# A change to a kernel

A Trainium2 kernel in raw Bass. Each change is traced through the code before it is run; then its result is given, and at the end why.

## The inputs

From the reference program:

~~~python
kernel_name = 'mk_adaln_ffn_d2_seqx_r4_1f9117'
~~~

The reference program's inputs, by name, type and shape:

~~~text
x: float32 [4, 512, 512]
fside_BxSxS_0: float32 [4, 512, 512]
cond_512: float32 [4, 128]
L0_cond_w: float32 [512]
L0_cond_u: float32 [512]
L0_ffn_gate_up_packed: int32 [2816, 64]
L0_ffn_gate_up_scales: float16 [4, 2816]
L0_ffn_down_packed: int32 [512, 176]
L0_ffn_down_scales: float16 [11, 512]
L1_cond_w: float32 [512]
L1_cond_u: float32 [512]
L1_ffn_ln_gamma: float32 [512]
L1_ffn_ln_beta: float32 [512]
L1_ffn_spline_bases: float32 [64, 8, 16]
L1_ffn_spline_slopes: float32 [64, 8, 16]
L1_ffn_output_scale: float32 [64]
~~~

## The kernel

This version passes the check below. Parts that the changes do not touch are left out, as marked.

~~~python
from contextlib import ExitStack
import concourse.bass as bass
import numpy as np
from concourse import mybir
B, T, C = 4, 512, 512
P = 128
CT = C // P
TC = T // P
NCH = B * TC
INNER = 1408
PAIRS = INNER // P
TD = 128
TILES, SLICE, GRID = 64, 8, 16
CLUSTERS = TILES // 8
FULL = 2
REST = PAIRS - 4 * FULL
WHOLE = 32 * REST
BIG = float(2.0 ** 126)
SEED = float(0x7EF311C3)
E30 = float(np.exp(np.float64(30.0)))
SELECT_AT = 3
UNPACK = (2, 2, 1, 1, 1, 1, 1, 1, 1, 1, 0)
GATHER_AT = 4
IN_DRAM = (0, 1, 2, 3, 4, 5, 6, 7, 12, 13)
CHUNKS = ((0, 2), (2, 4), (4, 8), (8, 12), (12, 16))
BY_ACT = (8, 9, 10, 11)
BY_DVE = (14, 15)
SCAN_AT = (0, 2, 4, 6, 8, 9, 10, 11)
WEIGH_AT = (1, 3, 5, 7, 9, 10, 11, 12)
DIVIDE_AT = (3, 5, 7, 9, 10, 11, 12, 13)
LAST_SCAN_AT = (0, 3, 5, 7)
LAST_WEIGH_AT = (1, 4, 6, 8)
LAST_DIVIDE_AT = (3, 6, 8, 10)
ROUND = float(2 ** 23)
SEED_E = 0.0506
def reciprocal_factors():
    cheb = np.polynomial.chebyshev.Chebyshev([0, 0, 0, 0, 0, 1]).convert(kind=np.polynomial.Polynomial)
    top = float(cheb(1 / SEED_E))
    num = np.array([1.0 if i == 0 else 0.0 for i in range(6)]) - cheb.coef / top / SEED_E ** np.arange(6)
    quot, _ = np.polynomial.polynomial.polydiv(num, np.array([1.0, -1.0]))
    roots = np.polynomial.polynomial.polyroots(quot)
    roots = [r for r in roots if r.imag > 0]
    lead = np.sqrt(quot[4])
    return [(float(np.sqrt(lead)), float(-np.sqrt(lead) * r.real), float(lead * r.imag ** 2)) for r in roots]
def build_program(nc, xT, kT, x, cond, w0, w1, u0, u1, gu_pack, gu_scale, dn_pack, dn_scale,
# ... lines 46 to 48 left out
    ALU, ACT, AX = mybir.AluOpType, mybir.ActivationFunctionType, mybir.AxisListType.X
# ... lines 50 to 53 left out
    shares = []
# ... lines 55 to 62 left out
    with ctx:
        def sb(name, shape, dt):
            return ctx.enter_context(nc.sbuf_tensor(name, shape, dt))
        def sem(name):
            return ctx.enter_context(nc.semaphore(name))
# ... lines 68 to 79 left out
        xf = sb("xf", [P, TC, C], f32)
        E = sb("E", [P, T], f32)
        vs = sb("vs", [P, 2, T], f32)
        ekv = sb("ekv", [P, T], f32)
        EU = sb("EU", [P, 2, T], f32)
        F = sb("F", [P, 2, 2, T], f32)
        G = sb("G", [P, 2, 2, T], f32)
        Tg = sb("Tg", [P, 2, T], f32)
        gam = sb("gam", [P, C], f32)
        bet = sb("bet", [P, C], f32)
# ... lines 90 to 108 left out
        cap = sb("cap", [P, 2, CT, B], f32)
# ... lines 110 to 130 left out
        DN = (FULL + REST) * C
# ... lines 132 to 141 left out
        KNOTS = SLICE * GRID
# ... lines 143 to 153 left out
        ps = ctx.enter_context(nc.psum_tensor("ps", [P, 8, 512], f32))
# ... lines 155 to 180 left out
        SSQ, RS, SUM, NMEAN, VAR, RSTD, VAREPS, SSQEPS, NBIAS = range(9)
        def rev(ap):
            return ap[:, ::-1]
# ... lines 184 to 195 left out
        CODES_GU, CODES_DN = CT, CT + REST + 1
        SPLIT, LOW_PARTS = 5, 5
        def bits(i):
            return unpack[i][2][1].bitcast(u16)
        def value(i):
            return unpack[i][2][1].bitcast(f16)
        def factor(i, scales):
            nt, (_, _, cols), _ = unpack[i]
            if i >= PAIRS + 4:
                return scales[:, cols].rearrange("p (m n) -> p m n", m=nt)
            return scales[:, cols].unsqueeze(1).broadcast_to([P, nt, cols.stop - cols.start])
        def unpack_with(j):
            return list(range(5, PAIRS + 6))[sum(UNPACK[:j]):sum(UNPACK[:j + 1])]
        def mixing(b, i):
            start = CT + 2 * CT * b
            places = (SCAN_AT, WEIGH_AT, DIVIDE_AT) if b < B - 1 else (LAST_SCAN_AT, LAST_WEIGH_AT, LAST_DIVIDE_AT)
            scan, weigh, divide = (start + where.index(i) if i in where else None for where in places)
            cap = start if (b, i) == (0, SCAN_AT[0]) else weigh + 1 if weigh is not None and weigh + 1 < len(steps) else None
            return scan, weigh, divide, cap
        def splits(b, i):
            if i < PAIRS or b == B - 1:
                return []
            ready = {m: max(PAIRS, DIVIDE_AT[CT + m]) for m in range(CT)}
            return [m for m in range(CT) if ready[m] == i]
        def addend(i):
            return q1[:, i, :] if i < CT else Tg[:, i - CT, :]
        def chosen_bank(b):
            half_bank = ps[0:TILES, (5, 5, 6, 0)[b], :].bitcast(bf16)
            return half_bank[:, (b == 1) * TC * P:((b == 1) + 1) * TC * P]
        def score_bank(t):
            bank, c = {NCH - 2: (0, 0), NCH - 1: (Y0, TC)}.get(t, (Y0 + 1, t % TC))
            return ps[:, bank, c * TILES:(c + 1) * TILES]
        def scores(b, lo, hi):
            bank, c = {NCH - 2: (0, 0), NCH - 1: (Y0, TC)}.get(TC * b + lo, (Y0 + 1, lo))
            return ps[:, bank, c * TILES:(c + hi - lo) * TILES].rearrange("p (c t) -> p c t", t=TILES)
        def chunk_of(c):
            return [lo <= c < hi for lo, hi in CHUNKS].index(True)
        signs_bank = ps[:, Y0, :].bitcast(bf16)[:, 0:C]
        def table_bank(i):
            return (5, 6, 1, 2)[i % 4]
        def turn_bank(c):
            return ps[:, c % FB, :]
        def ffn_bank(j, part):
            return ps[:, (2 * j + part) % FB, :]
        def y_bank(c):
            return ps[:, Y0 + c % YB, :]
        block = ctx.enter_context(nc.Block())
        @block.sync
        def _(sp):
            def load_k(n):
                b, m, _ = steps[first_of[n]]
                if n >= 2:
                    sp.wait_ge(s["own_exp_ready"], last_of[n - 2] + 1)
                    sp.wait_ge(s["value_scaled"], n - 1)
                    sp.wait_ge(s["side_capped"], n - 1)
                sp.dma_start(kbuf[:, n % 2, :], kT[m, :, b, :]).then_inc(s["side_loaded_%d" % (n % 2)], 16)
            def load_x(b):
                if b > 0:
                    sp.wait_ge(s["input_low"], 4 * b)
                sp.dma_start(xTb[:, :, :], xT[:, :, b, :].rearrange("m p t -> p m t")).then_inc(s["channels_loaded"], 16)
            load_k(0)
            for l, (wv, uv) in enumerate(((w0, u0), (w1, u1))):
                sp.dma_start(wl[:, l, :], wv).then_inc(s["decay_inputs_loaded"], 16)
                sp.dma_start(ul[:, l, :], uv).then_inc(s["decay_inputs_loaded"], 16)
            sp.dma_start(Tg[:, 1, :], cond.rearrange("(o b) t -> o (b t)", o=1).broadcast_to([P, B * TD])).then_inc(s["decay_inputs_loaded"], 16)
            sp.dma_start(gu_u, gu_pack).then_inc(s["gate_up_codes_loaded"], 16)
            sp.dma_start(gs_h, gu_scale).then_inc(s["gate_up_scales_loaded"], 16)
            load_k(1)
            load_x(0)
            sp.dma_start(dn_u, dn_pack).then_inc(s["down_codes_loaded"], 16)
            sp.dma_start(ds_h, dn_scale).then_inc(s["down_scales_loaded"], 16)
            sp.dma_start(Tg[0:TILES, 0, 0:SLICE * GRID], slopes.rearrange("t j g -> t (j g)")).then_inc(s["late_inputs_loaded"], 16)
            sp.dma_start(gam[:, :], gamma.rearrange("(o n) -> o n", o=1).broadcast_to([P, C])).then_inc(s["late_inputs_loaded"], 16)
            sp.dma_start(bet[:, :], beta.rearrange("(o n) -> o n", o=1).broadcast_to([P, C])).then_inc(s["late_inputs_loaded"], 16)
            sp.dma_start(z[:, 0:TC, :], x[0].rearrange("(c p) n -> p c n", p=P)).then_inc(s["first_rows_loaded"], 16)
            for n in range(2, 6):
                load_k(n)
            load_x(1)
            for n in range(6, 12):
                load_k(n)
            sp.wait_ge(s["weights_low"], PAIRS + 6)
            sp.wait_ge(s["weights_high"], PAIRS + 6)
            for b in range(1, B):
                sp.dma_start(z[:, TC * b:TC * (b + 1), :],
                             x[b].rearrange("(c p) n -> p c n", p=P)).then_inc(s["rows_loaded"], 16)
            for n in range(12, 14):
                load_k(n)
            load_x(2)
            for n in range(14, 22):
                load_k(n)
            load_x(3)
            for n in range(22, 32):
                load_k(n)
            sp.wait_ge(s["quotient_ready"], len(steps))
            sp.dma_start(tab[:, 0:KNOTS], bases.rearrange("t j g -> t (j g)")).then_inc(s["spline_tables_loaded"], 16)
            sp.dma_start(tab[:, KNOTS:], slopes.rearrange("t j g -> t (j g)")).then_inc(s["spline_tables_loaded"], 16)
            sp.dma_start(lookt[:, 2:3], oscale.rearrange("(t a) -> t a", a=1)).then_inc(s["spline_tables_loaded"], 16)
            for c in IN_DRAM:
                sp.wait_ge(s["residual_added"], c + 1)
                sp.dma_start(out[c // TC, (c % TC) * P:(c % TC + 1) * P, :], z[:, c, :]).then_inc(s["early_stored"], 16)
            for n, c in enumerate(BY_ACT + BY_DVE):
                sp.wait_ge(s["dve_finished"], n + 1)
                sp.dma_start(out[c // TC, (c % TC) * P:(c % TC + 1) * P, :], z[:, c, :]).then_inc(s["out_stored"], 16)
            sp.wait_ge(s["out_stored"], 16 * len(BY_ACT + BY_DVE))
            sp.wait_ge(s["out_added"], 16 * len(IN_DRAM))
        @block.gpsimd
        def _(g):
# ... lines 303 to 323 left out
            g.memset(run[:, :, :], BIG).then_inc(s["ranges_started"], 1)
            def exponentials(n):
                g.wait_ge(s["exp_ready"], n + 1)
                g.wait_ge(s["value_scaled"], n + 1)
                if n > 0:
                    g.wait_ge(s["forward_scanned"], 2 * last_of[n - 1] + 2)
                g.tensor_tensor(ekv[:, :], E[:, :], vs[:, n % 2, :], ALU.mult).then_inc(s["exp_value_ready"], 1)
            def seeded(k):
                i = k % 2
                g.wait_ge(s["own_value_ready"], k + 1)
                g.wait_ge(s["backward_scanned"], 2 * k + 2)
                g.tensor_tensor(G[:, i, 1, :], G[:, i, 1, :], F[:, i, 1, :], ALU.add).then_inc(s["numerator_summed"], 1)
                g.wait_ge(s["seed_ready"], k + 1)
                g.tensor_tensor(EU[:, i, :], G[:, i, 0, :], F[:, i, 0, :], ALU.mult).then_inc(s["denominator_seeded"], 1)
                g.wait_ge(s["numerator_summed"], k + 1)
                g.tensor_tensor(G[:, i, 1, :], G[:, i, 1, :], F[:, i, 0, :], ALU.mult).then_inc(s["numerator_seeded"], 1)
            def split_base(b, ms):
                for m in ms:
                    g.wait_ge(s["input_high"], CT * b + m + 1)
                    g.tensor_tensor(base_lo[:, m, :], xTb[:, m, :], base_hi[:, m, :], ALU.subtract).then_inc(s["input_low"], 1)
# ... lines 344 to 357 left out
            def low_part(i, n):
                _, (high, scales, cols), _ = unpack[i]
                cols = slice(cols.start, unpack[i + n - 1][1][2].stop)
                raised = (gs_h if i < PAIRS else ds_h)[:, cols]
                g.wait_ge(s["scales_high"], 1 if i < PAIRS else 2)
                g.tensor_tensor(scales[:, cols], raised, high[:, cols], ALU.subtract).then_inc(s["scales_low"], 1)
            def low_product(i):
                _, (_, scales, _), (_, lo) = unpack[i]
                g.wait_ge(s["weights_high"], i + 1)
                g.wait_ge(s["scales_low"], 1 if i < SPLIT else 2 if i < PAIRS else LOW_PARTS)
                g.tensor_tensor(lo, value(i), factor(i, scales), ALU.mult).then_inc(s["weights_low"], 1)
            exponentials(0)
# ... lines 370 to 390 left out
            low_product(4)
            def rows(t, first=True, second=True, cap=None, weigh=None):
                c, c1 = t % TC, (t - 1) % TC
                if second:
                    g.wait_ge(s["variance_ready"], t)
                    g.tensor_tensor(stat[:, RSTD, c1:c1 + 1], stat[:, VAREPS, c1:c1 + 1], half[:, :], ALU.pow).then_inc(s["variance_root"], 1)
                if first:
                    g.wait_ge(s["y_mean_square"], t + 1)
                    g.tensor_tensor(stat[:, RS, c:c + 1], stat[:, SSQEPS, c:c + 1], half[:, :], ALU.pow).then_inc(s["y_root"], 1)
                if cap is not None:
                    exponentials(shares[cap])
                if second and t < NCH:
                    g.wait_ge(s["normalised"], t)
                    g.tensor_tensor(xf[:, c1, :], xf[:, c1, :], gam[:, :], ALU.mult).then_inc(s["gamma_applied"], 1)
                if weigh is not None:
                    seeded(weigh)
                if first:
                    g.wait_ge(s["mixed_ready"], t + 1)
                    g.tensor_tensor(z[:, t, :], z[:, t, :], xf[:, c, :], ALU.add).then_inc(s["residual_added"], 1)
            def select_slice(b, lo=0, hi=TC):
                g.wait_ge(s["tile_chosen"], b + 1 if lo == 0 else b + 2)
                g.wait_ge(s["beta_applied"], TC * b + hi)
                rows = xf[:, lo:hi, :].rearrange("p c (t j) -> p (c t) j", j=SLICE)
                g.tensor_tensor(rows, rows, onehot[:, TC * b + lo:TC * b + hi, :].rearrange("p c t -> p (c t)").unsqueeze(2)
                                .broadcast_to([P, (hi - lo) * TILES, SLICE]), ALU.mult).then_inc(s["slice_selected"], 1)
            def mix(b, i):
                _, weigh, _, cap = mixing(b, i)
                if cap is not None and i < PAIRS:
                    exponentials(shares[cap])
                if weigh is not None:
                    seeded(weigh)
            def iteration(b, last):
                mix(b, -1)
                for j in range(PAIRS):
                    e = PAIRS * b + j
                    if b > 0 and j == SELECT_AT:
                        select_slice(b - 1)
                    g.wait_ge(s["hidden_high"], e + 1)
                    g.tensor_tensor(h_lo[:, j, :], Tg[:, j % 2, :], h_hi[:, j, :], ALU.subtract).then_inc(s["hidden_low"], 1)
                    if b > 0 and j == 0:
                        rows(TC * b, first=False)
                    if b == 0:
                        for i in unpack_with(j):
                            low_product(i)
                    mix(b, j)
                for c in range(TC):
                    rows(TC * b + c, second=c > 0, cap=mixing(b, PAIRS + c)[3], weigh=mixing(b, PAIRS + c)[1])
            g.wait_ge(s["late_inputs_loaded"], 16 * 3)
            for b in range(B):
                iteration(b, b == B - 1)
            rows(NCH, first=False)
            select_slice(B - 1, 0, 2)
            select_slice(B - 1, 2, 3)
            out_slices = out.rearrange("b t (k j) -> (b t k) j", j=SLICE)
            g.wait_ge(s["slice_places_ready"], 1)
            g.wait_ge(s["early_stored"], 16 * len(IN_DRAM))
            for c in IN_DRAM:
# ... lines 448 to 451 left out
        def _(a):
# ... lines 453 to 458 left out
            def scale_parts(n, scales, high, factor):
                a.wait_ge(s[("gate_up_scales_loaded", "down_scales_loaded")[n]], 16)
                a.activation(scales, scales, ACT.Copy, scale=factor).then_inc(s["scales_raised"], 1)
                a.wait_ge(s["scales_raised"], n + 1)
                a.activation(high, scales, ACT.Copy).then_inc(s["scales_high"], 1)
            def sign_carry(i):
                a.wait_ge(s["code_placed"], CODES_GU if i < PAIRS else CODES_GU + CODES_DN)
                a.activation(bits(i), bits(i), ACT.Copy, bias=float(0x7000)).then_inc(s["sign_carried"], 1)
            def exponentials(n):
                b, m, _ = steps[first_of[n]]
                a.wait_ge(s["side_capped"], n + 1)
                a.activation(E[:, :], E[:, :], ACT.Exp).then_inc(s["exp_ready"], 1)
                if n >= 2:
                    a.wait_ge(s["own_value_ready"], last_of[n - 2] + 1)
                    a.wait_ge(s["exp_value_ready"], n - 1)
                a.activation(vs[:, n % 2, :], kbuf[:, n % 2, :], ACT.Copy, scale=sc[:, b:b + 1]).then_inc(s["value_scaled"], 1)
            def own_exp(k):
                b, m, l = steps[k]
                if not fresh[k]:
                    a.wait_ge(s["side_capped"], shares[k] + 1)
                if k >= 1:
                    a.wait_ge(s["denominator_floored"], k)
                a.activation(own_ps, kbuf[:, shares[k] % 2, :], ACT.Exp, bias=ul[:, l, m:m + 1]).then_inc(s["own_exp_ready"], 1)
                a.wait_ge(s["own_exp_ready"], k + 1)
                a.activation(own_ps, own_ps, ACT.Copy, scale=kappa[:, l, m, b:b + 1]).then_inc(s["own_exp_scaled"], 1)
            def seed(k):
                i = k % 2
                a.wait_ge(s["denominator_floored"], k + 1)
                a.activation(F[:, i, 0, :].bitcast(i32), G[:, i, 0, :].bitcast(i32), ACT.Copy, scale=-1.0, bias=SEED).then_inc(s["seed_ready"], 1)
            def squares(k):
                i = k % 2
                a.wait_ge(s["numerator_seeded"], k + 1)
                if k >= 1 and steps[k - 1][2] == 0:
                    a.wait_ge(s["input_ready"], based_at[steps[k - 1][:2]] + 1)
                elif k >= 1:
                    a.wait_ge(s["quotient_ready"], k)
                for (sl, tt, _), dst in zip(factors, (work_ps, F[:, i, 0, :])):
                    a.activation(dst, EU[:, i, :], ACT.Square, scale=-sl, bias=sl + tt).then_inc(s["factor_squared"], 1)
            def tanh_x(b, m):
                if m == 0:
                    a.wait_ge(s["channels_loaded"], 16 * (b + 1))
                a.activation(xTb[:, m, :], xTb[:, m, :], ACT.Tanh, scale=0.5).then_inc(s["gate_tanh_ready"], 1)
            def split_base(b, ms):
                for m in ms:
                    a.wait_ge(s["input_ready"], 4 * b + m + 1)
                    if b > 0:
                        a.wait_ge(s["up_ready"], PAIRS * b)
                    a.activation(base_hi[:, m, :], xTb[:, m, :], ACT.Copy).then_inc(s["input_high"], 1)
# ... lines 507 to 541 left out
            def deviations(t):
                c = t % TC
                a.wait_ge(s["mean_ready"], t + 1)
                a.activation(junk[:, :], xf[:, c, :], ACT.Square, bias=stat[:, NMEAN, c:c + 1],
                             accum_out=stat[:, VAR, c:c + 1]).then_inc(s["deviations_summed"], 1)
                a.wait_ge(s["deviations_summed"], t + 1)
                a.activation(stat[:, VAREPS, c:c + 1], stat[:, VAR, c:c + 1], ACT.Copy, scale=1.0 / C, bias=1e-5).then_inc(s["variance_ready"], 1)
            def signs(t):
                a.wait_ge(s["beta_applied"], t + 1)
                if t > 0:
                    a.wait_ge(s["signs_turned"], t)
                a.activation(sgn[:, :], xf[:, t % TC, :], ACT.Sign).then_inc(s["signs_ready"], 1)
            def rows(t, first=True, second=True, third=True, mixes=(None, None, None, None)):
                c, c1 = t % TC, (t - 1) % TC
                if second:
                    deviations(t - 1)
                if first:
                    a.wait_ge(s["y_ready"], t + 1)
                    a.activation(junk[:, :], y_bank(c), ACT.Square, accum_out=stat[:, SSQ, c:c + 1]).then_inc(s["y_squares_summed"], 1)
                    a.wait_ge(s["y_squares_summed"], t + 1)
                    a.activation(stat[:, SSQEPS, c:c + 1], stat[:, SSQ, c:c + 1], ACT.Copy, scale=1.0 / C, bias=1e-6 / 64.0).then_inc(s["y_mean_square"], 1)
                if first and c == 0:
                    q1_row(t)
                if third and t != NCH - 1:
                    signs(t - 2)
                if second:
                    a.wait_ge(s["variance_root"], t)
                    a.activation(stat[:, NBIAS, c1:c1 + 1], stat[:, NMEAN, c1:c1 + 1], ACT.Copy, scale=stat[:, RSTD, c1:c1 + 1]).then_inc(s["shift_ready"], 1)
                    a.wait_ge(s["shift_ready"], t)
                    a.wait_ge(s["residual_added"], t)
                    a.activation(xf[:, c1, :], xf[:, c1, :], ACT.Identity, scale=stat[:, RSTD, c1:c1 + 1],
                                 bias=stat[:, NBIAS, c1:c1 + 1]).then_inc(s["normalised"], 1)
                if first and mixes[1] is not None:
                    seed(mixes[1])
                if first and mixes[3] is not None:
                    exponentials(shares[mixes[3]])
                if first:
                    a.wait_ge(s["x1_ready"], t + 1)
                    a.activation(y_bank(c), z[:, t, :], ACT.Tanh, scale=0.5).then_inc(s["x1_tanh_ready"], 1)
                    if t == NCH - 1:
                        signs(t - 2)
                        copy_signs(NCH - TC)
                    if mixes[2] is not None:
                        squares(mixes[2])
                    a.wait_ge(s["mixed_ready"], t + 1)
                    a.activation(stat[:, NMEAN, c:c + 1], stat[:, SUM, c:c + 1], ACT.Copy, scale=-1.0 / C).then_inc(s["mean_ready"], 1)
                if first and c + 1 < TC:
                    q1_row(t + 1)
            def q1_row(t):
                c, b = t % TC, t // TC
                a.wait_ge(s["quotient_turned"], t + 1)
                if b > 0:
                    a.wait_ge(s["slice_ready"], b)
                a.activation(xf[:, c, :].rearrange("p (r q m) -> p m q r", q=2, m=CT),
                             turn_bank(c).rearrange("p (m q r) -> p m q r", m=CT, q=2),
                             ACT.Copy).then_inc(s["quotient_rows"], 1)
            def copy_signs(t):
                a.wait_ge(s["signs_turned"], t + 1)
                if t > 0:
                    a.wait_ge(s["tile_scores_ready"], t)
                a.activation(sgn_turned[:, :], signs_bank, ACT.Copy).then_inc(s["signs_copied"], 1)
            def copy_chosen(b):
                a.wait_ge(s["chosen_turned"], TC * max(2, b + 1))
                if b == 0:
                    a.wait_ge(s["quotient_ready"], len(steps))
                a.activation(ohT[:, TC * P * b:TC * P * (b + 1)], chosen_bank(b), ACT.Copy).then_inc(s["chosen_copied"], 1)
            def copy_tables(pairs):
                for i in pairs:
                    a.wait_ge(s["tables_looked_up"], i + 1)
                    a.wait_ge(s["input_low"], B * CT)
                    both = ps[:, table_bank(i), :].rearrange("p (c k) -> p c k", c=2)
                    for dst, cols in ((looked, slice(0, KNOTS)), (looked_s, slice(KNOTS, 2 * KNOTS))):
                        a.activation(dst[:, 2 * KNOTS * i:2 * KNOTS * (i + 1)].rearrange("p (c k) -> p c k", c=2),
                                     both[:, :, cols], ACT.Copy).then_inc(s["tables_copied"], 1)
            def mix(b, i):
                scan, weigh, _, cap = mixing(b, i)
                if cap is not None and i < PAIRS:
                    exponentials(shares[cap])
                if weigh is not None and i < PAIRS:
                    seed(weigh)
                if scan is not None:
                    own_exp(scan)
                if weigh is not None and steps[weigh][2] == 0:
                    tanh_x(*steps[weigh][:2])
            def gate_tanh(b, j):
                e = PAIRS * b + j
                a.wait_ge(s["gate_ready"], e + 1)
                if j >= 2:
                    a.wait_ge(s["hidden_low"], e - 1)
                elif b > 0:
                    a.wait_ge(s["hidden_low"], PAIRS * b)
                a.activation(Tg[:, j % 2, :], ffn_bank(j, 0), ACT.Tanh, scale=2.0).then_inc(s["silu_tanh_ready"], 1)
# ... lines 634 to 680 left out
        def _(pe):
# ... lines 682 to 688 left out
            def product(j, part, m):
                cols = slice(2 * P * j + P * part, 2 * P * j + P * (part + 1))
                dst = ffn_bank(j, part)
                nc.tensor.matmul(dst, wg_hi[:, m, cols], base_hi[:, m, :], start=(m == 0), stop=False)
                nc.tensor.matmul(dst, wg_hi[:, m, cols], base_lo[:, m, :], start=False, stop=False)
                return nc.tensor.matmul(dst, wg_lo[:, m, cols], base_hi[:, m, :], start=False, stop=(m == CT - 1))
            def turn_signs(t):
                pe.wait_ge(s["signs_ready"], t + 1)
                if t % TC == 0:
                    pe.wait_ge(s["mixed_ready"], t + TC - 1)
                    pe.wait_ge(s["marks_copied"], 1)
                    pe.wait_ge(s["ranks_ready"], 1)
                else:
                    pe.wait_ge(s["signs_copied"], t)
                for m in range(CT):
                    last = nc.tensor.transpose(signs_bank[:, P * m:P * (m + 1)], sgn[:, P * m:P * (m + 1)], identh[:, :])
                last.then_inc(s["signs_turned"], 1)
            def score(t):
                pe.wait_ge(s["signs_copied"], t + 1)
                if t % TC == 0:
                    pe.wait_ge(s["mixed_ready"], t + TC)
                for m in range(CT):
                    nc.tensor.matmul(score_bank(t), sgn_turned[:, P * m:P * (m + 1)], marks[:, TILES * m:TILES * (m + 1)], start=(m == 0), stop=False)
                nc.tensor.matmul(score_bank(t), ones[0:1, :], rank_row[0:1, :], start=False, stop=True).then_inc(s["tile_scores_ready"], 1)
            def turn_quotient(b, cs):
                pe.wait_ge(s["quotient_ready"], 2 * CT * (b + 1))
                for c in cs:
                    if c >= FB:
                        pe.wait_ge(s["quotient_rows"], TC * b + c - FB + 1)
                    for m in range(CT):
                        last = nc.tensor.transpose(turn_bank(c)[:, P * m:P * (m + 1)], q1[:, m, P * c:P * (c + 1)], ident[:, :])
                    last.then_inc(s["quotient_turned"], 1)
            def turn_chosen(b):
                pe.wait_ge(s["tile_chosen"], b + 1 if b < B - 1 else b + 3)
                for c in range(TC):
                    nc.tensor.transpose(chosen_bank(b)[:, c * P:(c + 1) * P], onehot[:, TC * b + c, :], identh[:, :]).then_inc(s["chosen_turned"], 1)
            def look_up(pairs):
                for i in pairs:
                    pe.wait_ge(s["chosen_copied"], i // 2 + 1)
                    if i >= 4:
                        pe.wait_ge(s["tables_copied"], 2 * (i - 3))
                    for c in range(2 * i, 2 * i + 2):
                        for part in range(3):
                            last = nc.tensor.matmul(ps[:, table_bank(i), 2 * KNOTS * (c % 2):2 * KNOTS * (c % 2 + 1)],
                                                    ohT[:, c * P:(c + 1) * P], tab_part[:, part, :], start=(part == 0), stop=(part == 2))
                    last.then_inc(s["tables_looked_up"], 1)
            for b in range(B):
# ... lines 736 to 769 left out
                for c in range(TC):
# ... lines 771 to 778 left out
                    for j in range(PAIRS):
# ... lines 780 to 783 left out
                        nc.tensor.matmul(dst, h_hi[:, j, rows], wd_lo[:, j, :], start=False, stop=False)
                        last = nc.tensor.matmul(dst, h_lo[:, j, rows], wd_hi[:, j, :], start=False, stop=(j == PAIRS - 1))
                    last.then_inc(s["y_ready"], 1)
                    if c < YB:
                        turn_quotient(b, range(FB) if c == 0 else range(FB, TC))
                turn_signs(TC * b)
            for t in range(NCH - TC, NCH):
                score(t)
                if t + 1 < NCH:
                    turn_signs(t + 1)
                if t == NCH - TC:
                    for i in range(B - 1):
                        turn_chosen(i)
            pe.wait_ge(s["tables_in_parts"], 3)
            pe.wait_ge(s["chosen_copied"], B - 1)
            look_up(range(4))
            turn_chosen(B - 1)
            look_up(range(4, 8))
            pe.wait_ge(s["ranges_updated"], B)
            for i in range(2):
                nc.tensor.transpose(ps[0:TILES, 3, P * i:P * (i + 1)], run[:, i, :], ident[:, :]).then_inc(s["ranges_turned"], 1)
            pe.wait_ge(s["ranges_in_parts"], 3)
            for c in range(NCH):
                last = nc.tensor.matmul(ps[:, Y0 + 1, 12 * c:12 * (c + 1)], ohT[:, c * P:(c + 1) * P],
                                        look_part[:, :, :].rearrange("p a b -> p (a b)"), start=True, stop=True)
            last.then_inc(s["range_looked_up"], 1)
        @block.vector
        def _(v):
            count = {}
            def await_step(sem, n):
                count[sem] = count.get(sem, 0) + n
                v.wait_ge(sem, count[sem])
            def link(ins, sem=s["chain_step"]):
                ins.then_inc(sem, 1)
                await_step(sem, 1)
            def code_bits(dst, src, m):
                left = 9 - 4 * m
                nc.vector.tensor_scalar(dst.bitcast(u16), src, abs(left), 0x1E00,
                                        ALU.logical_shift_left if left > 0 else ALU.logical_shift_right,
                                        ALU.bitwise_and).then_inc(s["code_placed"], 1)
            def gate_up_codes():
                v.wait_ge(s["gate_up_codes_loaded"], 16)
                for m in range(CT):
                    code_bits(wg_lo[:, m, :], gu_u, m)
            def down_codes():
                v.wait_ge(s["down_codes_loaded"], 16)
                full = wd_lo[:, 0:CT * FULL, :].rearrange("p (i m) n -> p i m n", m=CT)
                for m in range(CT):
                    code_bits(full[:, :, m, :], dn_u[:, 0:FULL * C].rearrange("p (i n) -> p i n", i=FULL), m)
                rest = dn_u[:, FULL * C:].rearrange("p (t n) -> p t n", t=REST)
                for t in range(REST):
                    code_bits(wd_lo[0:WHOLE, CT * FULL + t, :], rest[0:WHOLE, t, :], t)
                code_bits(wd_lo[WHOLE:P, CT * FULL:PAIRS, :], rest[WHOLE:P, :, :], REST)
            def products(i):
                _, (scales, _, _), (hi, _) = unpack[i]
                v.wait_ge(s["sign_carried"], i + 1)
                nc.vector.tensor_scalar(bits(i), bits(i), 0x8FFF, None, ALU.bitwise_and).then_inc(s["value_masked"], 1)
                v.wait_ge(s["value_masked"], i + 1)
                v.wait_ge(s["scales_high"], 1 if i < PAIRS else 2)
                nc.vector.tensor_tensor(hi, value(i), factor(i, scales), ALU.mult).then_inc(s["weights_high"], 1)
            def exponentials(n):
                v.wait_ge(s["side_loaded_%d" % (n % 2)], 16 * (n // 2 + 1))
                if n > 0:
                    v.wait_ge(s["exp_value_ready"], n)
                    v.wait_ge(s["forward_scanned"], 2 * last_of[n - 1] + 2)
                nc.vector.tensor_scalar(E[:, :], kbuf[:, n % 2, :], 30.0, None, ALU.min).then_inc(s["side_capped"], 1)
            def scans(k):
                b, m, l = steps[k]
                i = k % 2
                d = decay_ps[:, (l * CT + m) * B + b:(l * CT + m) * B + b + 1]
                v.wait_ge(s["exp_ready"], shares[k] + 1)
                if k >= 2:
                    v.wait_ge(s["quotient_ready"], k - 1)
                for dst, src in enumerate((E, ekv)):
                    if dst == 1:
                        v.wait_ge(s["exp_value_ready"], shares[k] + 1)
                    nc.vector.tensor_tensor_scan(F[:, i, dst, :], d.broadcast_to([P, T]), src[:, :], 0.0,
                                                 ALU.mult, ALU.add).then_inc(s["forward_scanned"], 1)
                v.wait_ge(s["forward_scanned"], 2 * k + 2)
                nc.vector.tensor_scalar(edge_ps.unsqueeze(2), F[:, i, :, T - 1:T], turn[:, l, m, b:b + 1], None,
                                        ALU.mult).then_inc(s["edge_set"], 1)
                v.wait_ge(s["edge_set"], k + 1)
                for dst in range(2):
                    nc.vector.tensor_tensor_scan(rev(G[:, i, dst, :]), d.broadcast_to([P, T]), rev(F[:, i, dst, :]),
                                                 edge_ps[:, dst:dst + 1], ALU.mult, ALU.add).then_inc(s["backward_scanned"], 1)
            def own_weight(k):
                b, m, l = steps[k]
                i = k % 2
                v.wait_ge(s["own_exp_scaled"], k + 1)
                v.wait_ge(s["backward_scanned"], 2 * k + 2)
                nc.vector.scalar_tensor_tensor(F[:, i, 1, :], own_ps, cap[:, l, m, b:b + 1], vs[:, shares[k] % 2, :],
                                               ALU.min, ALU.mult).then_inc(s["own_value_ready"], 1)
            def add_own(k):
                if k is not None:
                    b, m, l = steps[k]
                    i = k % 2
                    nc.vector.scalar_tensor_tensor(own_ps, own_ps, cap[:, l, m, b:b + 1], G[:, i, 0, :],
                                                   ALU.min, ALU.add).then_inc(s["denominator_summed"], 1)
            def floor_under(k):
                if k is not None:
                    b, m, l = steps[k]
                    i = k % 2
                    v.wait_ge(s["denominator_summed"], k + 1)
                    nc.vector.tensor_scalar(G[:, i, 0, :], own_ps, floor[:, l, m, b:b + 1], None, ALU.max).then_inc(s["denominator_floored"], 1)
            def first_factor(k):
                if k is not None:
                    i = k % 2
                    v.wait_ge(s["numerator_seeded"], k + 1)
                    v.wait_ge(s["factor_squared"], 2 * k + 1)
                    nc.vector.scalar_tensor_tensor(work_ps, work_ps, factors[0][2], G[:, i, 1, :],
                                                   ALU.add, ALU.mult).then_inc(s["first_factor_applied"], 1)
            def second_factor(k):
                if k is not None:
                    b, m, l = steps[k]
                    i = k % 2
                    v.wait_ge(s["first_factor_applied"], k + 1)
                    v.wait_ge(s["factor_squared"], 2 * k + 2)
                    if l == 1 and b > 0:
                        v.wait_ge(s["quotient_turned"], TC * b)
                    nc.vector.scalar_tensor_tensor(q1[:, m, :] if l else work_ps, F[:, i, 0, :], factors[1][2],
                                                   work_ps, ALU.add, ALU.mult).then_inc(s["quotient_ready"], 1)
            def gate_input(k):
                if k is not None and steps[k][2] == 0:
                    b, m, _ = steps[k]
                    v.wait_ge(s["quotient_ready"], k + 1)
                    v.wait_ge(s["gate_tanh_ready"], based_at[(b, m)] + 1)
                    nc.vector.scalar_tensor_tensor(xTb[:, m, :], xTb[:, m, :], 1.0, work_ps, ALU.add, ALU.mult).then_inc(s["input_ready"], 1)
            def weigh_and_divide(w, r):
                add_own(w)
                first_factor(r)
                floor_under(w)
                second_factor(r)
                gate_input(r)
            def divide(k):
                first_factor(k)
                second_factor(k)
                gate_input(k)
# ... lines 921 to 959 left out
            divide(1)
            own_weight(2)
            add_own(2)
            floor_under(2)
            products(1)
            scans(3)
            v.wait_ge(s["marks_made"], 1)
            nc.vector.tensor_copy(marks[:, :], ps[:, TR0, 0:CT * TILES]).then_inc(s["marks_copied"], 1)
            divide(2)
            own_weight(3)
            add_own(3)
            floor_under(3)
            for i in range(2, 5):
                products(i)
            divide(3)
            def rows(t, first=True, second=True, third=True, mixes=(None, None, None, None), start=None, middle=None):
                c, c1, c2 = t % TC, (t - 1) % TC, (t - 2) % TC
                scan, w, r, _ = mixes
                if third:
                    v.wait_ge(s["gamma_applied"], t - 1)
                    nc.vector.tensor_tensor(xf[:, c2, :], xf[:, c2, :], bet[:, :], ALU.add).then_inc(s["beta_applied"], 1)
                if start:
                    start()
                add_own(w)
                floor_under(w)
                if first:
                    v.wait_ge(s["y_root"], t + 1)
                    v.wait_ge(s["first_rows_loaded" if t < TC else "rows_loaded"], 16 if t < TC else 16 * (B - 1))
                    nc.vector.scalar_tensor_tensor(z[:, t, :], y_bank(c), stat[:, RS, c:c + 1], z[:, t, :],
                                                   ALU.mult, ALU.add).then_inc(s["x1_ready"], 1)
                if not first:
                    first_factor(r)
                if first:
                    if middle:
                        middle()
                    v.wait_ge(s["x1_tanh_ready"], t + 1)
                    v.wait_ge(s["quotient_rows"], t + 1)
                    nc.vector.scalar_tensor_tensor(xf[:, c, :], y_bank(c), 1.0, xf[:, c, :], ALU.add, ALU.mult,
                                                   accum_out=stat[:, SUM, c:c + 1]).then_inc(s["mixed_ready"], 1)
                    first_factor(r)
                second_factor(r)
                gate_input(r)
                if scan is not None:
                    scans(scan)
            def split_base(b, ms):
                for m in ms:
                    v.wait_ge(s["input_high"], CT * b + m + 1)
                    nc.vector.tensor_tensor(base_lo[:, m, :], xTb[:, m, :], base_hi[:, m, :], ALU.subtract).then_inc(s["input_low"], 1)
            def choose(b, lo=0, hi=TC):
                n = hi - lo
                oh = onehot[:, TC * b + lo:TC * b + hi, :]
                v.wait_ge(s["tile_scores_ready"], TC * b + hi)
                link(nc.vector.tensor_reduce(best[:, lo:hi], scores(b, lo, hi), axis=AX, op=ALU.max))
                link(nc.vector.tensor_tensor(oh, scores(b, lo, hi), best[:, lo:hi].unsqueeze(2).broadcast_to([P, n, TILES]), ALU.is_equal), s["tile_chosen"])
            def gather(b, lo=0, hi=TC):
                v.wait_ge(s["slice_selected"], b + 1 if lo == 0 else b + 2)
                nc.vector.tensor_reduce(xs[:, TC * b + lo:TC * b + hi, :], xf[:, lo:hi, :].rearrange("p c (t j) -> p c j t", j=SLICE),
                                        axis=AX, op=ALU.add).then_inc(s["slice_ready"], 1)
            def ranges(b):
                oh = onehot[:, TC * b:TC * (b + 1), :]
                xb = xs[:, TC * b:TC * (b + 1), :]
                link(nc.vector.tensor_scalar(ts[:, :, :], oh, -2.0 * BIG, BIG, ALU.mult, ALU.add))
                v.wait_ge(s["slice_ready"], b + 1 if b < B - 1 else b + 2)
                nc.vector.tensor_reduce(tmn[:, 0, :], xb, axis=AX, op=ALU.min).then_inc(s["range_step"], 1)
                nc.vector.tensor_reduce(tmn[:, 1, :], xb, axis=AX, op=ALU.max, negate=True).then_inc(s["range_step"], 1)
                await_step(s["range_step"], 2)
                for i in range(2):
                    nc.vector.tensor_tensor(held[:, i, :, :], ts[:, :, :], tmn[:, i, :].unsqueeze(2).broadcast_to([P, TC, TILES]), ALU.max).then_inc(s["range_step"], 1)
                await_step(s["range_step"], 2)
                link(nc.vector.tensor_reduce(mkv[:, :, :], held[:, :, :, :].rearrange("p i c t -> p i t c"), axis=AX, op=ALU.min))
                nc.vector.tensor_tensor(run[:, :, :], run[:, :, :], mkv[:, :, :], ALU.min).then_inc(s["ranges_updated"], 1)
                v.wait_ge(s["ranges_updated"], b + 1)
            def mix(b, i):
                scan, weighs, divides, _ = mixing(b, i)
                weigh_and_divide(weighs, divides)
                if scan is not None:
                    scans(scan)
            def mix_first(b, i):
                _, weighs, _, cap = mixing(b, i)
                if cap is not None:
                    exponentials(shares[cap])
                if weighs is not None:
                    own_weight(weighs)
            def three_parts(full, rest, parts, sem):
                src = full
                for i in range(3):
                    nc.vector.tensor_copy(parts[:, i, :], src).then_inc(sem, 1)
                    if i < 2:
                        await_step(sem, 1)
                        link(nc.vector.tensor_tensor(rest, src, parts[:, i, :], ALU.subtract))
                        src = rest
            v.wait_ge(s["ranks_ready"], 2)
            v.wait_ge(s["ranges_started"], 1)
            for b in range(B):
                mix_first(b, -1)
                mix(b, -1)
                for j in range(PAIRS):
# ... lines 1057 to 1060 left out
                    v.wait_ge(s["silu_ready"], e + 1)
                    v.wait_ge(s["up_ready"], e + 1)
                    nc.vector.tensor_tensor(Tg[:, j % 2, :], Tg[:, j % 2, :], ffn_bank(j, 1), ALU.mult).then_inc(s["hidden_ready"], 1)
                    if b > 0 and j < 2:
                        rows(TC * b + j, first=False, second=j == 0, mixes=mixing(b, j))
                    if b > 0 and j == SELECT_AT:
                        choose(b - 1)
                    if b > 0 and j == GATHER_AT:
                        gather(b - 1)
                    if b == 0:
                        for i in unpack_with(j):
                            products(i)
                    if b == 0 or j >= 2:
                        mix(b, j)
                for c in range(TC):
                    rows(TC * b + c, second=c > 0, third=c > 1, mixes=mixing(b, PAIRS + c),
                         start=lambda: (mix_first(b, PAIRS + c), split_base(b + 1, splits(b, PAIRS + c - 1) if c == TC - 1 else [])),
                         middle=lambda: split_base(b + 1, splits(b, PAIRS + c - 1) if 0 < c < TC - 1 else []))
                    if b == B - 1:
                        for i in ((0, 1), (2,), (), ())[c]:
                            ranges(i)
                    if b == B - 1 and c == 2:
                        v.wait_ge(s["spline_tables_loaded"], 48)
                        three_parts(tab, tab_rest, tab_part, s["tables_in_parts"])
            rows(NCH, first=False)
            last = TC - 1
            v.wait_ge(s["mean_ready"], NCH)
            v.wait_ge(s["hidden_low"], PAIRS * B)
            nc.vector.scalar_tensor_tensor(Tg[:, 0, :], xf[:, last, :], stat[:, NMEAN, last:last + 1], gam[:, :],
                                           ALU.add, ALU.mult).then_inc(s["last_scaled"], 1)
            v.wait_ge(s["variance_root"], NCH)
            v.wait_ge(s["residual_added"], NCH)
            v.wait_ge(s["last_scaled"], 1)
            nc.vector.scalar_tensor_tensor(xf[:, last, :], Tg[:, 0, :], stat[:, RSTD, last:last + 1], bet[:, :],
                                           ALU.mult, ALU.add).then_inc(s["beta_applied"], 1)
            choose(B - 1, 0, 2)
            choose(B - 1, 2, 3)
# ... lines 1098 to 1157 left out
def kernel(x, fside_BxSxS_0, cond_512, L0_cond_w, L0_cond_u, L0_ffn_gate_up_packed, L0_ffn_gate_up_scales,
# ... lines 1159 to 1196 left out
    for name, a in arrays.items():
        a = np.ascontiguousarray(a)
        feed[f"in_{name}"] = a
        args.append(nc.dram_tensor(f"in_{name}", a.shape, mybir.dt.from_np(a.dtype), kind="ExternalInput").ap())
    args.append(nc.dram_tensor("out_0", (B, T, C), mybir.dt.float32, kind="ExternalOutput").ap())
# ... lines 1202 to 1205 left out
~~~

## The check

Each version is built for the chip and then run in the instruction-level simulator with its race detector on. The run must end, and the outputs must be finite and agree with the reference within bounds. A version can fail by a data race, a semaphore race, a deadlock, NaN or inf, wrong values, a read of memory that it has not written, or a refusal by the build. The simulator fills memory that was never written with NaN and refuses most reads of bytes that still belong to an earlier tile. The race detector takes semaphore waits and drains, with what follows from them, as order. Queue order serves between TensorE's matmuls and transposes, except in the row-tile case below; on another engine it does not order a compute instruction's write after an earlier compute instruction's read, whatever the distance. It also counts as data races, when nothing orders them, two engines on one PSUM bank and 32-partition quadrant, reads included; two matmuls from different row tiles of one tiling mode into one bank and quadrant; and two Pool instructions in which different Q7 cores both read or both write the same 16 partitions, the cores being counted from each operand's start partition. A wait on an engine's compute instruction covers its earlier compute instructions. Most reads of SBUF or PSUM bytes last written under another tensor's name are refused, padding included.

## Change 1, to the kernel above

~~~diff
--- before.py
+++ after.py
@@ -415,11 +415,14 @@
                                 .broadcast_to([P, (hi - lo) * TILES, SLICE]), ALU.mult).then_inc(s["slice_selected"], 1)
             def mix(b, i):
                 _, weigh, _, cap = mixing(b, i)
-                if cap is not None and i < PAIRS:
-                    exponentials(shares[cap])
                 if weigh is not None:
                     seeded(weigh)
+            def mix_first(b, i):
+                cap = mixing(b, i)[3]
+                if cap is not None:
+                    exponentials(shares[cap])
             def iteration(b, last):
+                mix_first(b, -1)
                 mix(b, -1)
                 for j in range(PAIRS):
                     e = PAIRS * b + j
@@ -429,6 +432,7 @@
                     g.tensor_tensor(h_lo[:, j, :], Tg[:, j % 2, :], h_hi[:, j, :], ALU.subtract).then_inc(s["hidden_low"], 1)
                     if b > 0 and j == 0:
                         rows(TC * b, first=False)
+                    mix_first(b, j)
                     if b == 0:
                         for i in unpack_with(j):
                             low_product(i)
@@ -560,9 +564,11 @@
                     a.activation(junk[:, :], y_bank(c), ACT.Square, accum_out=stat[:, SSQ, c:c + 1]).then_inc(s["y_squares_summed"], 1)
                     a.wait_ge(s["y_squares_summed"], t + 1)
                     a.activation(stat[:, SSQEPS, c:c + 1], stat[:, SSQ, c:c + 1], ACT.Copy, scale=1.0 / C, bias=1e-6 / 64.0).then_inc(s["y_mean_square"], 1)
+                if first and mixes[2] is not None:
+                    squares(mixes[2])
                 if first and c == 0:
                     q1_row(t)
-                if third and t != NCH - 1:
+                if third and not first:
                     signs(t - 2)
                 if second:
                     a.wait_ge(s["variance_root"], t)
@@ -571,20 +577,20 @@
                     a.wait_ge(s["residual_added"], t)
                     a.activation(xf[:, c1, :], xf[:, c1, :], ACT.Identity, scale=stat[:, RSTD, c1:c1 + 1],
                                  bias=stat[:, NBIAS, c1:c1 + 1]).then_inc(s["normalised"], 1)
-                if first and mixes[1] is not None:
-                    seed(mixes[1])
-                if first and mixes[3] is not None:
-                    exponentials(shares[mixes[3]])
                 if first:
                     a.wait_ge(s["x1_ready"], t + 1)
                     a.activation(y_bank(c), z[:, t, :], ACT.Tanh, scale=0.5).then_inc(s["x1_tanh_ready"], 1)
                     if t == NCH - 1:
                         signs(t - 2)
                         copy_signs(NCH - TC)
-                    if mixes[2] is not None:
-                        squares(mixes[2])
+                    if mixes[1] is not None:
+                        seed(mixes[1])
+                    if mixes[3] is not None:
+                        exponentials(shares[mixes[3]])
                     a.wait_ge(s["mixed_ready"], t + 1)
                     a.activation(stat[:, NMEAN, c:c + 1], stat[:, SUM, c:c + 1], ACT.Copy, scale=-1.0 / C).then_inc(s["mean_ready"], 1)
+                    if third and t != NCH - 1:
+                        signs(t - 2)
                 if first and c + 1 < TC:
                     q1_row(t + 1)
             def q1_row(t):
@@ -798,15 +804,18 @@
             pe.wait_ge(s["chosen_copied"], B - 1)
             look_up(range(4))
             turn_chosen(B - 1)
-            look_up(range(4, 8))
+            look_up(range(4, 5))
             pe.wait_ge(s["ranges_updated"], B)
             for i in range(2):
                 nc.tensor.transpose(ps[0:TILES, 3, P * i:P * (i + 1)], run[:, i, :], ident[:, :]).then_inc(s["ranges_turned"], 1)
+            look_up(range(5, 6))
             pe.wait_ge(s["ranges_in_parts"], 3)
+            pe.wait_ge(s["chosen_copied"], B)
             for c in range(NCH):
                 last = nc.tensor.matmul(ps[:, Y0 + 1, 12 * c:12 * (c + 1)], ohT[:, c * P:(c + 1) * P],
                                         look_part[:, :, :].rearrange("p a b -> p (a b)"), start=True, stop=True)
             last.then_inc(s["range_looked_up"], 1)
+            look_up(range(6, 8))
         @block.vector
         def _(v):
             count = {}
@@ -972,33 +981,38 @@
             for i in range(2, 5):
                 products(i)
             divide(3)
-            def rows(t, first=True, second=True, third=True, mixes=(None, None, None, None), start=None, middle=None):
+            def rows(t, first=True, second=True, third=True, mixes=(None, None, None, None), start=None, ahead=None):
                 c, c1, c2 = t % TC, (t - 1) % TC, (t - 2) % TC
                 scan, w, r, _ = mixes
-                if third:
-                    v.wait_ge(s["gamma_applied"], t - 1)
-                    nc.vector.tensor_tensor(xf[:, c2, :], xf[:, c2, :], bet[:, :], ALU.add).then_inc(s["beta_applied"], 1)
-                if start:
-                    start()
-                add_own(w)
-                floor_under(w)
+                def shift():
+                    if third:
+                        v.wait_ge(s["gamma_applied"], t - 1)
+                        nc.vector.tensor_tensor(xf[:, c2, :], xf[:, c2, :], bet[:, :], ALU.add).then_inc(s["beta_applied"], 1)
                 if first:
+                    if t == NCH - 1:
+                        shift()
+                    if ahead:
+                        ahead()
                     v.wait_ge(s["y_root"], t + 1)
                     v.wait_ge(s["first_rows_loaded" if t < TC else "rows_loaded"], 16 if t < TC else 16 * (B - 1))
                     nc.vector.scalar_tensor_tensor(z[:, t, :], y_bank(c), stat[:, RS, c:c + 1], z[:, t, :],
                                                    ALU.mult, ALU.add).then_inc(s["x1_ready"], 1)
-                if not first:
+                    if start:
+                        start()
+                    add_own(w)
                     first_factor(r)
-                if first:
-                    if middle:
-                        middle()
+                    floor_under(w)
+                    second_factor(r)
+                    gate_input(r)
                     v.wait_ge(s["x1_tanh_ready"], t + 1)
                     v.wait_ge(s["quotient_rows"], t + 1)
                     nc.vector.scalar_tensor_tensor(xf[:, c, :], y_bank(c), 1.0, xf[:, c, :], ALU.add, ALU.mult,
                                                    accum_out=stat[:, SUM, c:c + 1]).then_inc(s["mixed_ready"], 1)
-                    first_factor(r)
-                second_factor(r)
-                gate_input(r)
+                    if t < NCH - 1:
+                        shift()
+                else:
+                    shift()
+                    weigh_and_divide(w, r)
                 if scan is not None:
                     scans(scan)
             def split_base(b, ms):
@@ -1073,9 +1087,10 @@
                     if b == 0 or j >= 2:
                         mix(b, j)
                 for c in range(TC):
+                    low = splits(b, PAIRS + c - 1) if c > 0 else []
                     rows(TC * b + c, second=c > 0, third=c > 1, mixes=mixing(b, PAIRS + c),
-                         start=lambda: (mix_first(b, PAIRS + c), split_base(b + 1, splits(b, PAIRS + c - 1) if c == TC - 1 else [])),
-                         middle=lambda: split_base(b + 1, splits(b, PAIRS + c - 1) if 0 < c < TC - 1 else []))
+                         start=lambda: (mix_first(b, PAIRS + c), split_base(b + 1, low if c < TC - 1 else [])),
+                         ahead=lambda: split_base(b + 1, low if c == TC - 1 else []))
                     if b == B - 1:
                         for i in ((0, 1), (2,), (), ())[c]:
                             ranges(i)
~~~

### Trace

1. Hunks in order.
- Pool `mix`/`mix_first`: `exponentials(shares[cap])` leaves `mix` and runs after `h_lo` and before `low_product`. Touches ekv, E, vs, exp_value_ready.
- ACT `rows`: `squares(mixes[2])` goes before `q1_row` and the normalise; `seed` and `exponentials` go after the x1 Tanh; `signs(t-2)` goes after NMEAN when `first`. Touches work_ps, F, E, vs, sgn.
- PE tail: look_up(4), range transposes (bank 3), look_up(5), waits, range matmuls (bank Y0+1), look_up(6..7); a new wait `chosen_copied >= B`.
- DVE `rows`: z first, then `start`, then the weigh/divide chain, the mix product, and `shift` (beta) last, except at t = 15. `middle` becomes `ahead`.
- DVE loop: `low` split lists; c = 1, 2 go in `start`, c = 3 in `ahead`.

2. Places. With CT = 4 and PAIRS = 11, rows c is i = 11 + c. Under the non-last lists, i = 11 holds scan idx 7, weigh idx 6, divide idx 5; i = 12 holds weigh 7, divide 6; i = 13 holds divide 7; i = 14 holds none. For b = 3 the LAST lists end at 10, so all four rows have empty mixes. In b = 0, idx 5 is k = 9, and each k appears to have its own share, from the 32 `load_k` calls.

3. Pool move. Can exponentials(n) wait on something Pool itself does later? It waits `exp_ready n+1`, `value_scaled n+1` and `forward_scanned 2*last_of[n-1]+2`. First trip, (0,0): cap = 4, whose previous scan is k = 3, printed before the loop (`scans(3)`). At i = 1: w = 4, cap = 5; scans(4) is at i = 0 on DVE. At i = 10: w is idx 5, cap idx 6; scans(5) is at i = 9. ACT's Exp waits `side_capped`; DVE's cap waits `exp_value_ready n`, the previous trip's product. Nothing there needs `low_product` of the same j in the printed lines: of other engines, `products(i)` waits only on ACT's sign_carried and scales. ACT's own place for the mix inside j is left out.
`mix_first(b, -1)` finds no index and does nothing. Rows still issue their own cap, so none is issued twice or lost: the old `mix` skipped i >= PAIRS, and the new calls go only to j <= 10. ekv stays protected by the forward_scanned wait.

4. Rows c = 0, ACT against DVE against Pool, b = 0, t = 0. ACT: y square, y_mean_square = 1, squares(9). That waits `numerator_seeded 10`, from Pool's seeded(9) in mix(0,10), earlier than Pool's rows, and `input_ready` for k = 8, from DVE's mix(0,10). Pool: y_root after y_mean_square, then exponentials(11), which waits. DVE: y_root, x1_ready, then cap(11), own_weight(10), add_own(10), first_factor(9) (`factor_squared 19`, already issued on ACT), floor(10), second_factor(9), gate_input(9). ACT after x1_ready: Tanh, seed(10) (needs floor(10), which needs no later ACT line), exponentials(11) (side_capped 12 is given). Pool goes on: ekv(11), then seeded(10), given own_value and seed_ready. DVE then mixes after x1_tanh and quotient_rows; q1_row(0) precedes ACT's x1 wait and needs only PE turns. No loop in these lines.

5. Rows c = 1. ACT: deviations(0) after mean_ready 1; y_mean_square; squares(10) waits numerator_seeded 11, Pool's seeded(10) in rows c = 0, and input_ready of k = 9. Neither depends on ACT's c = 1. Normalise waits variance_root 1 (Pool's first act in rows(1)) and residual_added 1 (the end of Pool's rows(0)). Then x1, seed(11), exponentials(12). Pool's exponentials(12) stands before its `normalised` wait, and ACT gives normalised first, then exp_ready: no circle. c = 2: squares(11) needs seeded(11), Pool's c = 1.

6. own_exp for scan idx 7 waits `denominator_floored` of idx 6 and may wait `side_capped`; both now follow x1 on DVE. Question: is ACT's `mix(b, PAIRS + c)` before or after its `rows`? If before, y_mean_square would never come. Those ACT lines are left out. The printed ACT `mix` orders cap, seed, own_exp, which fits a call after rows; nothing printed shows the other place.

7. Data races of squares moved early. It writes work_ps and F[:, i, 0]. Last readers: work_ps by second_factor/gate_input of k-1, covered by the input_ready or quotient_ready wait; F[:, i, 0] by Pool's two products, covered by numerator_seeded, since a wait on an engine's compute instruction covers its earlier compute instructions. Bank overlap: it may now run beside scans(7) reading decay_ps and edge_ps. At i = 10 the same pairing already arises in the old code (divide idx 4 while scans(5) from i = 9 still runs, as floor(4) precedes the scan). The bank assignment lines are left out, but the diff adds no new kind of pair. The Trainium skill's PSUM page makes bank by quadrant the unit of guarding.

8. DVE order inside the row. first_factor now precedes floor(w); it touches work_ps and G of the other parity, since r = w-1. floor still waits `denominator_summed`, second_factor waits `first_factor_applied`, and gate_input waits `quotient_ready`. own_weight then add_own is an unaltered adjacent sequence. The `not first` branch calls `weigh_and_divide(w, r)`, with all its waits; with None it does nothing.

9. shift. gamma_applied t-1 comes from Pool rows(t-1), before the point in question. The beta row c2 is neither c nor c1, so the mix product on row c does not meet it. ACT signs(t-2) at t = 2 needs beta 1: DVE's shift after mixed_ready 3; ACT's mean waits that same mix, then signs. At t = 3, signs(1) waits signs_turned 1: PE's turn_signs(0) needs signs_ready 1 (ACT t = 2) and mixed_ready 3, both earlier. At t = 15, signs(13) comes before ACT's mean, so beta 14 must come before mixed 16; `if t == NCH - 1: shift()` is at the head. Its turn wait, signs_turned 13, needs mixed_ready 15 and signs_ready 13 (ACT at t = 14, after mean). Closed.

10. Splits. splits(b, 11) = [0, 1], 12 gives [2], 13 gives [3]. DVE does these at c = 1, 2 after x1 and at c = 3 before y_root, where `start` stood before. They wait input_high from ACT, whose call is left out; its input_ready comes from the previous c (gate_input idx 5 at c = 0, idx 7 at c = 2). The lambdas are called within the same trip, so `low` and `c` are current. b = 3 yields [].

11. PE tail. look_up(4): chosen_copied 3, tables_copied 2, bank 5; i = 5: tables_copied 4, bank 6; i = 6: chosen_copied 4, tables_copied 6, bank 1; i = 7: tables_copied 8, bank 2. The range matmuls read ohT to column 16*P, and the old look_up(6) had ordered the last quarter; `pe.wait_ge(s["chosen_copied"], B)` replaces it. Banks 3 and Y0+1 are not table banks. Does DVE or ACT need tables 6 and 7 before ranges_in_parts reaches 3? Those consumers are left out; ranges(b) as printed needs only scores and slices.

12. Weighing. Printed lines give no circle, missing wait or new unguarded operand. The riskiest new access is the range matmul's read of ohT ahead of look_up(6), closed by the chosen_copied wait; next is the early squares, closed by numerator_seeded and input_ready. What remains is a possible deadlock in the omitted ACT and tail lines. The forecast is a pass.

Verdict before the run: it passes the check (chance of passing: 80 in 100).

### Result

The version passed the check. It also gave the right result on a Trainium2 chip.

## Why change 1 passed

A near version deadlocked:

~~~text
DeadlockException: Deadlock detected!
simulate(): machine quiescent with 44 timeline(s) still parked — deadlock:
  core 0 I-121: parked on SemWait { wait: SyncWait { sync_type: semaphore, id: 141, ant_name: Some("own_exp_ready"), wait_mode: sem_ge_imm, wait_value: Some(12), wait_reg: None }, receive_overhead_ns: 0 }
  core 0 I-1242: parked on SemWait { wait: SyncWait { sync_type: semaphore, id: 148, ant_name: Some("denominator_floored"), wait_mode: sem_ge_imm, wait_value: Some(11), wait_reg: None }, receive_overhead_ns: 8 }
[cut]
~~~

From that version to this one (the hunks that bear on the fault; 2 others are left out):

~~~diff
--- before.py
+++ after.py
@@ -565,7 +565,9 @@
                     a.wait_ge(s["y_squares_summed"], t + 1)
                     a.activation(stat[:, SSQEPS, c:c + 1], stat[:, SSQ, c:c + 1], ACT.Copy, scale=1.0 / C, bias=1e-6 / 64.0).then_inc(s["y_mean_square"], 1)
+                if first and mixes[2] is not None:
+                    squares(mixes[2])
                 if first and c == 0:
                     q1_row(t)
-                if third and t != NCH - 1:
+                if third and not first:
                     signs(t - 2)
                 if second:
@@ -576,8 +578,4 @@
                     a.activation(xf[:, c1, :], xf[:, c1, :], ACT.Identity, scale=stat[:, RSTD, c1:c1 + 1],
                                  bias=stat[:, NBIAS, c1:c1 + 1]).then_inc(s["normalised"], 1)
-                if first and mixes[1] is not None:
-                    seed(mixes[1])
-                if first and mixes[3] is not None:
-                    exponentials(shares[mixes[3]])
                 if first:
                     a.wait_ge(s["x1_ready"], t + 1)
@@ -586,8 +584,12 @@
                         signs(t - 2)
                         copy_signs(NCH - TC)
-                    if mixes[2] is not None:
-                        squares(mixes[2])
+                    if mixes[1] is not None:
+                        seed(mixes[1])
+                    if mixes[3] is not None:
+                        exponentials(shares[mixes[3]])
                     a.wait_ge(s["mixed_ready"], t + 1)
                     a.activation(stat[:, NMEAN, c:c + 1], stat[:, SUM, c:c + 1], ACT.Copy, scale=-1.0 / C).then_inc(s["mean_ready"], 1)
+                    if third and t != NCH - 1:
+                        signs(t - 2)
                 if first and c + 1 < TC:
                     q1_row(t + 1)
~~~

The fragile place is row t = 0, with weigh k = 10 and divide k = 9. DVE now runs `add_own(w)`, `first_factor(r)`, `floor_under(w)`, so the floor of 10 sits behind `v.wait_ge(s["factor_squared"], 2 * k + 1)`, value 19, which `squares(9)` supplies. This version puts `squares(mixes[2])` on ACT ahead of the x1 wait and `seed(mixes[1])` after the x1 Tanh, so factor_squared arrives first.

In the near version `seed(10)` stood before the x1 wait and `squares(9)` after it. ACT's seed waits `denominator_floored` 11; DVE cannot floor 10 until `squares(9)`, which is behind that seed. The message shows a wait on `denominator_floored` at 11, likely ACT's seed(10), and one on `own_exp_ready` at 12, likely SP's `load_k`, starved because own_exp(11) was never reached. The rule is in-order issue with blocking waits, read from code and message.

The original kernel had the same ACT order, but its DVE ran `floor_under(w)` before x1 and `first_factor(r)` after the mix product, which broke the circle.

A second circle lay behind the first (not run): at t = 2 `signs(0)` before the x1 wait needs beta_applied 1, while DVE's `shift()` follows a product needing x1_tanh_ready 3. Here `signs(t - 2)` follows the mean.

The trace in hindsight. Step 4 decided it: factor_squared 19 is issued on ACT before the floor that seed(10) awaits; step 9 closes the signs circle at t = 2.

Step 8 is false in "own_weight then add_own is an unaltered adjacent sequence": at c = 1, `start` now puts split_base for m = 0, 1 between them.

Step 9 is false in "beta 14 must come before mixed 16": mixed 16 waits x1_tanh_ready 16 and quotient_rows 16, both issued ahead of signs(13), so no circle forced that order.

Step 12 ranks the ohT read riskiest; the near run points to the seed and squares order.

Steps 6, 7, 10 and 11 leaned on left-out lines (ACT's mix call, bank assignments, input_high's caller, Y0 and the table consumers); the simulator run settles these for this build.

To carry over. When a DVE chain is reordered so that a floor follows a factor, check that ACT issues the squares feeding that factor before the seed that waits on that floor, and likewise each wait moved across the x1 handshake.
